# A change to a kernel

A Trainium2 kernel in Tile. Each change is traced through the code before it is run; then its result is given, and at the end why.

## The kernel

This version passes the check below. Parts that the changes do not touch are left out, as marked.

~~~python
from contextlib import ExitStack
import concourse.bass as bass
import concourse.tile as tile
from concourse import mybir
from concourse.masks import make_identity
from concourse._compat import with_exitstack
FP = mybir.dt.float32
AF = mybir.ActivationFunctionType
ALU = mybir.AluOpType
AX = mybir.AxisListType
PSUM = bass.MemoryType.PSUM
DRAM = bass.MemoryType.DRAM
P = 128
BK = 512
HEAD = 8
GRP = 4
SLOT = 32
KS = 16
I32 = mybir.dt.int32
FR = mybir.dt.float32r
MAX_LOGIT = 75
HI = -4096
def _cuts(n, w):
    return [(s, min(w, n - s)) for s in range(0, n, w)]
# ... lines 25 to 47 left out
):
    nc = tc.nc
    N, C = x.shape
    assert C == P
    HD = wq.shape[0]
    assert HD == C * HEAD
    KC = HD // P
    NG = C // GRP
    rows = _cuts(N, P)
    NT = len(rows)
    NF = N // P
    REM = N - NF * P
    cols = _cuts(N, BK)
    NC = len(cols)
    assert NC <= 6
    EPS = 1e-5
    const = ctx.enter_context(tc.tile_pool(name="const", bufs=1))
    keep = ctx.enter_context(tc.tile_pool(name="keep", bufs=1))
    dram = ctx.enter_context(tc.tile_pool(name="dram", bufs=1, space=DRAM))
    ident = const.tile([P, P], FP, name="ident")
    make_identity(nc, ident)
    ones = const.tile([P, P], FP, name="ones")
    nc.gpsimd.memset(ones, 1.0)
    eps = const.tile([P, 1], FP, name="eps")
    nc.gpsimd.memset(eps, EPS)
    x_sb = keep.tile([P, NT, C], FP, name="x_sb")
    deg = keep.tile([P, NT], FP, name="deg")
    nc.gpsimd.memset(deg, 1.0)
# ... lines 76 to 81 stand in the diff
    rowbase = keep.tile([P, NT], FP, name="rowbase")
    with tc.tile_pool(name="iotas", bufs=1) as ip:
        ri = ip.tile([P, N], I32, name="ri")
        nc.gpsimd.iota(ri, pattern=[[-1, N]], base=N, channel_multiplier=0)
        nc.vector.tensor_copy(revj, ri)
        bi = ip.tile([P, NT], I32, name="bi")
        nc.gpsimd.iota(bi, pattern=[[P, NT]], base=0, channel_multiplier=1)
        nc.vector.tensor_copy(rowbase, bi)
        nc.vector.tensor_scalar_mul(rowbase, rowbase, float(N))
    adj_flat = adj.rearrange("n m -> (n m)").rearrange("(e o) -> e o", o=1)
    def columns(pool, m, sz, t, idx, val):
        k = m.shape[1]
        f = pool.tile([P, k], FP, name="col_f")
        nc.vector.tensor_scalar(f[:sz], m[:sz], -1.0, float(N), ALU.mult, ALU.add)
        nc.vector.tensor_copy(idx[:sz], f[:sz])
        e = pool.tile([P, k], FP, name="ent_f")
        nc.vector.tensor_scalar(
            e[:sz], f[:sz], rowbase[:sz, t : t + 1], float(N * N - 1), ALU.add, ALU.min
        )
        at = pool.tile([P, k], I32, name="ent")
        nc.vector.tensor_copy(at[:sz], e[:sz])
        for i in range(k):
            nc.gpsimd.indirect_dma_start(
                out=val[:sz, i : i + 1],
                out_offset=None,
                in_=adj_flat,
                in_offset=bass.IndirectOffsetOnAxis(ap=at[:sz, i : i + 1], axis=0),
            )
        there = pool.tile([P, k], FP, name="there")
# ... lines 111 to 117 stand in the diff
        m = pool.tile([P, KS], FP, name="key_m")
        for i in range(0, KS, 8):
            if i:
                nc.vector.scalar_tensor_tensor(
                    key[:sz], key[:sz], m[:sz, i - 1 : i], key[:sz], ALU.is_lt, ALU.mult
                )
            nc.vector.max(m[:sz, i : i + 8], key[:sz])
        nc.vector.tensor_copy(last[:sz, t : t + 1], m[:sz, KS - 1 : KS])
        columns(pool, m, sz, t, nbr[:, t], nval[:, t])
    def load_rows(eng, dst, src):
        if NF:
            eng.dma_start(dst[:, :NF], src[: NF * P].rearrange("(t p) c -> p t c", p=P))
        if REM:
            eng.dma_start(dst[:REM, NF], src[NF * P :])
    def store_rows(eng, dst, src):
        if NF:
            eng.dma_start(dst[: NF * P].rearrange("(t p) c -> p t c", p=P), src[:, :NF])
        if REM:
            eng.dma_start(dst[NF * P :], src[:REM, NF])
    load_rows(nc.sync, x_sb, x)
    def row_of(pool, src, name):
        r = pool.tile([1, src.shape[0]], FP, name=name)
        nc.sync.dma_start(r, src.rearrange("(o c) -> o c", o=1))
        return r
    def column_of(pool, src, name):
        r = pool.tile([src.shape[0], 1], FP, name=name)
        nc.sync.dma_start(r, src.rearrange("(c o) -> c o", o=1))
        return r
    def transposed(pool, work, ps, src, name):
        r, c = src.shape
        nr, ncc = r // P, c // P
        nat = work.tile([P, nr, c], FP, name=f"{name}_nat", tag="w_nat")
        nc.sync.dma_start(nat, src.rearrange("(t p) c -> p t c", p=P))
        dst = pool.tile([P, ncc, r], FP, name=name)
# ... lines 152 to 160 left out
    def norm_relu(pool, ps, name):
# ... lines 162 to 165 left out
        for t, (_, sz) in enumerate(rows):
# ... lines 167 to 172 left out
        for t, (_, sz) in enumerate(rows):
# ... lines 174 to 178 left out
        for t0, tw in _cuts(NT, 4):
            pt = ps.tile([P, BK], FP, name="ln_ps", tag="tr")
            s0 = rows[t0][0]
# ... lines 182 to 189 left out
    with ExitStack() as ph:
        lp = ph.enter_context(tc.tile_pool(name="l0", bufs=1))
        ap = ph.enter_context(tc.tile_pool(name="l0_adj", bufs=3))
        tp = ph.enter_context(tc.tile_pool(name="l0_adjT", bufs=3))
        ps = ph.enter_context(tc.tile_pool(name="l0_ps", bufs=4, space=PSUM))
        pm = ph.enter_context(tc.tile_pool(name="l0_pm", bufs=2, space=PSUM))
# ... lines 196 to 198 left out
        for t, (r0, sz) in enumerate(rows):
# ... lines 200 to 202 left out
            at = tp.tile([P, NT, P], FP, name="a_tr")
            for m0, mw in _cuts(NT, 4):
                pt = ps.tile([P, 4, P], FP, name="a_ps", tag="tr")
                whole = sum(rows[m0 + m][1] == P for m in range(mw))
# ... lines 207 to 215 left out
                    nc.scalar.copy(at[:REM, NF, :sz], pt[:REM, whole, :sz])
            store_rows(nc.gpsimd, adjT[:, r0 : r0 + sz], at[:, :, :sz])
        h, hT = norm_relu(lp, ps, "0")
        dinv = lp.tile([P, NT], FP, name="dinv")
        nc.scalar.activation(dinv, deg, AF.Sqrt)
        nc.vector.tensor_scalar_add(dinv, dinv, 1e-8)
        nc.vector.reciprocal(dinv, dinv)
        fc = lp.tile([P, NT, C], FP, name="fc")
        for t, (r0, sz) in enumerate(rows):
            pf = pm.tile([P, C], FP, name="fc_ps", tag="mm")
            nc.tensor.matmul(pf[:sz], hT[:, r0 : r0 + sz], w0_sb, start=True, stop=False)
            nc.tensor.matmul(pf[:sz], ones[0:1, :sz], b0_sb, start=False, stop=True)
            nc.vector.tensor_scalar_mul(fc[:sz, t], pf[:sz], dinv[:sz, t : t + 1])
        for t, (r0, sz) in enumerate(rows):
            at = tp.tile([P, NT, P], FP, name="a_tr")
            load_rows(nc.sync, at[:, :, :sz], adjT[:, r0 : r0 + sz])
            po = pm.tile([P, C], FP, name="l0_o", tag="mm")
            for m, (_, mz) in enumerate(rows):
                nc.tensor.matmul(
                    po[:sz], at[:mz, m, :sz], fc[:mz, m], start=m == 0, stop=m == NT - 1
                )
            nc.vector.scalar_tensor_tensor(
                x_sb[:sz, t], po[:sz], dinv[:sz, t : t + 1], x_sb[:sz, t], ALU.mult, ALU.add
            )
    VW = HEAD + 1
    q_c = dram.tile([P, N + 1, HEAD], FP, name="q_c")
    k_c = dram.tile([P, N + 1, HEAD], FP, name="k_c")
    v_c = dram.tile([P, N + 1, VW], FP, name="v_c")
# ... lines 244 to 251 stand in the diff
            return [(0, n, sh, r)]
        return [(0, P - sh, sh, r), (P - sh, n, 0, r + 1)]
    def from_heads(eng, dst, src, d, t0, nt, n=P):
        for p0, p1, c, r in runs(d, t0, n):
            eng.dma_start(dst[p0:p1], src[c : c + p1 - p0, r : r + nt])
# ... lines 257 to 265 stand in the diff
        op = ph.enter_context(tc.tile_pool(name="l1o", bufs=2))
        ps = ph.enter_context(tc.tile_pool(name="l1p_ps", bufs=2, space=PSUM))
        pm = ph.enter_context(tc.tile_pool(name="l1p_pm", bufs=6, space=PSUM))
        def by_head(src, name, bound=None):
            nat = wk_pool.tile([P, KC, C], FP, name=f"{name}_nat", tag="w_nat")
            nc.sync.dma_start(nat, src.rearrange("(t p) c -> p t c", p=P))
            if bound is not None:
                sq = wk_pool.tile([P, KC, C], FP, name="sq")
                n2 = wk_pool.tile([P, KC], FP, name="n2")
                nc.vector.tensor_tensor(sq, nat, nat, ALU.mult)
                nc.vector.reduce_sum(n2, sq, axis=AX.X)
                nc.vector.tensor_reduce(bound, n2, axis=AX.X, op=ALU.max)
            dst = lp.tile([P, HEAD, C], FP, name=name)
            for i0, iw in _cuts(KC, 4):
                pt = ps.tile([P, BK], FP, name="w_ps", tag="tr")
                for i in range(iw):
                    nc.tensor.transpose(pt[:, i * P : (i + 1) * P], nat[:, i0 + i], ident)
                c0, cw = i0 * P // HEAD, iw * P // HEAD
                nc.vector.tensor_copy(
                    dst[:, :, c0 : c0 + cw],
                    pt[:, : iw * P].rearrange("p (c h) -> p h c", h=HEAD),
                )
            return dst
        wT = [
            by_head(w, f"wT{i}", top[:, i : i + 1] if i < 2 else None)
            for i, w in enumerate((wq, wk, wv))
        ]
        _, hT = norm_relu(lp, ps, "1")
        zero = lp.tile([P, VW], FP, name="zero")
        nc.gpsimd.memset(zero, 0.0)
        for dst in (q_c, k_c, v_c):
            nc.sync.dma_start(dst[:, N], zero[:, : dst.shape[2]])
        for c0, cw in cols:
            for i, (dst, wd) in enumerate(((q_c, HEAD), (k_c, HEAD), (v_c, VW))):
                ot = op.tile([P, BK, wd], FP, name=f"qkv{i}")
                if i == 2:
                    nc.gpsimd.memset(ot[:, :, HEAD:], 1.0)
                for e in range(HEAD):
                    pq = pm.tile([P, BK], FP, name="qkv_ps", tag="mm")
                    nc.tensor.matmul(
                        pq[:, :cw], wT[i][:, e], hT[:, c0 : c0 + cw], start=True, stop=True
                    )
                    scale = 0.5 * C**-0.5 if i == 0 else 1.0
                    if e % 2:
                        nc.scalar.mul(ot[:, :cw, e], pq[:, :cw], scale)
# ... lines 311 to 333 stand in the diff
                    f[e].bitcast(I32), raw.bitcast(I32), HI, None, ALU.bitwise_and
                )
# ... lines 336 to 527 stand in the diff
        g_l = ph.enter_context(tc.tile_pool(name="l1g_l", bufs=1, space=PSUM))
        g_t = ph.enter_context(tc.tile_pool(name="l1g_t", bufs=1, space=PSUM))
        g_o = ph.enter_context(tc.tile_pool(name="l1g_o", bufs=1, space=PSUM))
        q_f = dram.tile([N, P, HEAD], FP, name="q_f")
# ... lines 532 to 559 stand in the diff
            for r0, sz in rows:
                for src, dst in ((q_c, q_f), (k_c, k_f), (v_c, v_f)):
                    b = gw.tile([P, P, src.shape[2]], FP, name="bounce", tag="b")
                    nc.sync.dma_start(b[:, :sz], src[:, r0 : r0 + sz])
                    nc.sync.dma_start(dst[r0 : r0 + sz].rearrange("r c h -> c r h"), b[:, :sz])
        def flat(src):
            return src.rearrange("r c h -> (r c) h")
        with tc.For_i(0, heads) as d:
            nat = []
            for src in (q_f, k_f, v_f):
                a = gp.tile([P, NT, src.shape[2]], FP, name=f"g_nat{len(nat)}")
                f = flat(src)[bass.ds(d * N, N)]
                load_rows(nc.sync, a, f)
                nat.append(a)
            q, k, v = nat
            kT = gp.tile([HEAD, N], FP, name="g_kT")
            for t, (r0, sz) in enumerate(rows):
                pt = g_t.tile([P, BK], FP, name="g_tr", tag="tr")
                nc.tensor.transpose(pt[:HEAD, :sz], k[:sz, t], ident[:sz, :sz])
                nc.vector.tensor_copy(kT[:, r0 : r0 + sz], pt[:HEAD, :sz])
            o = gp.tile([P, NT, HEAD], FP, name="g_o")
            for t, (r0, sz) in enumerate(rows):
                an = gw.tile([P, N], FP, name="g_adj")
                nc.sync.dma_start(an[:sz], adj[r0 : r0 + sz])
                pt = g_t.tile([P, BK], FP, name="g_tr", tag="tr")
                nc.tensor.transpose(pt[:HEAD, :sz], q[:sz, t], ident[:sz, :sz])
                qT = gw.tile([HEAD, P], FP, name="g_qT")
                nc.vector.tensor_copy(qT[:, :sz], pt[:HEAD, :sz])
                pl = g_l.tile([P, NC, BK], FP, name="g_l")
                for c, (c0, cw) in enumerate(cols):
                    nc.tensor.matmul(
                        pl[:sz, c, :cw], qT[:, :sz], kT[:, c0 : c0 + cw], start=True, stop=True
                    )
                    nc.vector.tensor_tensor(
                        an[:sz, c0 : c0 + cw], an[:sz, c0 : c0 + cw], pl[:sz, c, :cw], ALU.add
                    )
                mx = gw.tile([P, 1], FP, name="g_mx")
                nc.vector.tensor_reduce(mx[:sz], an[:sz], axis=AX.X, op=ALU.max)
                nc.vector.tensor_scalar_mul(mx[:sz], mx[:sz], -2.0)
                nc.scalar.activation(an[:sz], an[:sz], AF.Exp, bias=mx[:sz], scale=2.0)
                po = g_o.tile([P, VW], FP, name="g_acc")
                for m, (m0, mz) in enumerate(rows):
                    pt = g_t.tile([P, BK], FP, name="g_tr", tag="tr")
                    nc.tensor.transpose(
                        pt[:mz, :sz], an[:sz, m0 : m0 + mz], ident[:sz, :sz]
                    )
                    pT = gw.tile([P, P], FP, name="g_pT")
                    nc.vector.tensor_copy(pT[:mz, :sz], pt[:mz, :sz])
                    nc.tensor.matmul(
                        po[:sz], pT[:mz, :sz], v[:mz, m], start=m == 0, stop=m == NT - 1
                    )
                rs = gw.tile([P, 1], FP, name="g_rs")
                nc.vector.reciprocal(rs[:sz], po[:sz, HEAD:])
                nc.vector.tensor_scalar_mul(o[:sz, t], po[:sz, :HEAD], rs[:sz])
            store_rows(nc.sync, flat(o_f)[bass.ds(d * N, N)], o)
        with tc.For_i(0, once):
            for r0, sz in rows:
# ... lines 617 to 645 stand in the diff
        ap = ph.enter_context(tc.tile_pool(name="l2_adj", bufs=4))
        ps = ph.enter_context(tc.tile_pool(name="l2_ps", bufs=2, space=PSUM))
        wnT = transposed(lp, wk_pool, ps, wn2, "wnT")
        wcT = transposed(lp, wk_pool, ps, wc2, "wcT")
        bias = column_of(lp, bn2, "bn2_sb")
        bc_sb = column_of(lp, bc2, "bc2_sb")
        g_sb = column_of(lp, gamma, "g_sb")
        be_sb = column_of(lp, beta, "be_sb")
        nc.vector.tensor_tensor(bias, bias, bc_sb, ALU.add)
        h, hT = norm_relu(lp, ps, "2")
        di = lp.tile([P, NT], FP, name="di")
        nc.vector.tensor_scalar(di, deg, 0.0, None, ALU.is_equal)
        nc.vector.tensor_tensor(di, di, deg, ALU.add)
        nc.vector.reciprocal(di, di)
        diB = lp.tile([P, N], FP, name="diB")
        for t, (r0, sz) in enumerate(rows):
            dg = lp.tile([P, P], FP, name="dg", tag="dg", bufs=2)
            nc.vector.tensor_scalar_mul(dg[:sz, :sz], ident[:sz, :sz], di[:sz, t : t + 1])
            pd = ps.tile([P, BK], FP, name="d_ps", tag="tr")
            nc.tensor.matmul(pd[:, :sz], ones[:sz], dg[:sz, :sz], start=True, stop=True)
            nc.scalar.copy(diB[:, r0 : r0 + sz], pd[:, :sz])
        ag = lp.tile([C, N], FP, name="ag")
        with tc.tile_pool(name="l2_pa", bufs=1, space=PSUM) as pa:
            pg = pa.tile([C, NC, BK], FP, name="pg")
            for t, (r0, sz) in enumerate(rows):
                a = ap.tile([P, N], FP, name="a2")
                nc.sync.dma_start(a[:sz], adj[r0 : r0 + sz])
# ... lines 673 to 708 left out
    with ExitStack() as ph:
        lp = ph.enter_context(tc.tile_pool(name="l3", bufs=1))
# ... lines 711 to 717 left out
        with tc.tile_pool(name="l3w", bufs=1) as wk_pool, tc.tile_pool(
            name="l3_pw", bufs=4, space=PSUM
        ) as ps, tc.tile_pool(name="l3_tab", bufs=4) as tp:
# ... lines 721 to 742 left out
        def gated(pool, t, sz, idx, val, k):
            g = pool.tile([P, k, 2 * C], FP, name="g")
            for i in range(k):
                nc.gpsimd.indirect_dma_start(
                    out=g[:sz, i],
                    out_offset=None,
                    in_=gate_d,
                    in_offset=bass.IndirectOffsetOnAxis(ap=idx[:sz, i : i + 1], axis=0),
# ... lines 751 to 763 left out
        with tc.tile_pool(name="l3_more", bufs=2) as mp, tc.tile_pool(
            name="l3_mps", bufs=1, space=PSUM
        ) as ps:
# ... lines 767 to 777 left out
            with tc.For_i(0, rounds):
                for t, (r0, sz) in enumerate(rows):
                    key = mp.tile([P, N], FP, name="key")
# ... lines 781 to 799 left out
        gp = ph.enter_context(tc.tile_pool(name="l3_g", bufs=4))
        sm = ph.enter_context(tc.tile_pool(name="l3_sm", bufs=2))
        ps = ph.enter_context(tc.tile_pool(name="l3_ps", bufs=3, space=PSUM))
        pm = ph.enter_context(tc.tile_pool(name="l3_pm", bufs=3, space=PSUM))
        for t, (r0, sz) in enumerate(rows):
            z = gated(gp, t, sz, nbr[:, t], nval[:, t], KS)
            pu = ps.tile([C, P], FP, name="sup_ps")
# ... lines 807 to 813 left out
            po = pm.tile([P, C], FP, name="l3_o")
# ... lines 815 to 847 left out
~~~

## The check

Each version is built for the chip and then run in the instruction-level simulator with its race detector on. The run must end, and the outputs must be finite and agree with the reference within bounds. A version can fail by a data race, a semaphore race, a deadlock, NaN or inf, wrong values, a read of memory that it has not written, or a refusal by the build. The simulator fills memory that was never written with NaN and refuses most reads of bytes that still belong to an earlier tile. Tile gives a tile its slot at its first write; tiles of one tag take their slots in the order in which the code first writes them, while other ready work may be reordered; a deadlock over slots is found when the kernel is built.

## Change 1, to the kernel above

~~~diff
--- before.py
+++ after.py
@@ -76,6 +76,7 @@
     adjT = dram.tile([N, N], FP, name="adjT")
     nbr = keep.tile([P, NT, KS], I32, name="nbr")
     nval = keep.tile([P, NT, KS], FP, name="nval")
+    nc.gpsimd.memset(nval, 0.0)
     last = keep.tile([P, NT], FP, name="last")
     nc.gpsimd.memset(last, 0.0)
     revj = keep.tile([P, N], FP, name="revj")
@@ -111,7 +112,7 @@
         nc.vector.tensor_scalar(there[:sz], m[:sz], 0.0, None, ALU.is_gt)
         nc.vector.tensor_tensor(val[:sz], val[:sz], there[:sz], ALU.mult)
     def neighbours(pool, big, t, sz, a):
-        key = big.tile([P, N], FP, name="key")
+        key = big.tile([P, N], FP, name="key", tag="big")
         nc.vector.scalar_tensor_tensor(
             key[:sz], a[:sz], 0.0, revj[:sz], ALU.not_equal, ALU.mult
         )
@@ -244,8 +245,10 @@
     o_c = dram.tile([P, N, HEAD], FP, name="o_c")
     KW = NF * P + P
     VT = GRP * NT * VW
-    kT_d = dram.tile([NG, P, KW], FP, name="kT_d")
-    v_d = dram.tile([NG, P, VT + GRP * SLOT], FP, name="v_d")
+    q_n = dram.tile([N, C, HEAD], FP, name="q_n")
+    kv_n = dram.tile([N + 1, C, 2 * HEAD], FP, name="kv_n")
+    more_n = dram.tile([N, C, VW], FP, name="more_n")
+    o_g = dram.tile([NG, P, GRP * NT * VW], FP, name="o_g")
     def runs(d, t0, n=P):
         sh, r = d * N % P, d * N // P + t0
         if sh + n <= P:
@@ -257,9 +260,9 @@
     def to_heads(eng, dst, src, d, t0, nt, n=P):
         for p0, p1, c, r in runs(d, t0, n):
             eng.dma_start(dst[c : c + p1 - p0, r : r + nt], src[p0:p1])
-    top = keep.tile([P, 3], FP, name="top")
-    amax = keep.tile([P, NT], FP, name="amax")
-    nc.gpsimd.memset(amax, 0.0)
+    top = keep.tile([P, 4], FP, name="top")
+    x1_d = dram.tile([N, C], FP, name="x1_d")
+    store_rows(nc.sync, x1_d, x_sb)
     with ExitStack() as ph:
         lp = ph.enter_context(tc.tile_pool(name="l1p", bufs=1))
         wk_pool = ph.enter_context(tc.tile_pool(name="l1w", bufs=2))
@@ -311,23 +314,48 @@
                     else:
                         nc.vector.tensor_scalar_mul(ot[:, :cw, e], pq[:, :cw], scale)
                 nc.sync.dma_start(dst[:, c0 : c0 + cw], ot[:, :cw])
+    def load_wo(lp, wk_pool, ps, tag):
+        wo_nat = wk_pool.tile([P, HD], FP, name="wo_nat", tag=tag)
+        nc.sync.dma_start(wo_nat, wo)
+        wo_h = wo_nat.rearrange("p (c k) -> p k c", k=HEAD)
+        woT = lp.tile([P, HEAD, C], FP, name="woT")
+        for k0, kw in _cuts(HEAD, 4):
+            pt = ps.tile([P, 4, C], FP, name="wo_ps", tag="tr")
+            for k in range(kw):
+                nc.tensor.transpose(pt[:, k], wo_h[:, k0 + k], ident)
+            nc.vector.tensor_copy(woT[:, k0 : k0 + kw], pt[:, :kw])
+        return woT
+    def project_out(op, ps, woT, t):
+        r0, sz = rows[t]
+        o = op.tile([P, P, HEAD], FP, name="o_cr", tag="tmp")
+        nc.sync.dma_start(o[:, :sz], o_c[:, r0 : r0 + sz])
+        yield
+        po = ps.tile([P, C], FP, name="l1_o", tag="tr")
+        for k in range(HEAD):
+            nc.tensor.matmul(
+                po[:sz], o[:, :sz, k], woT[:, k], start=k == 0, stop=k == HEAD - 1
+            )
+        nc.vector.tensor_tensor(x_sb[:sz, t], x_sb[:sz, t], po[:sz], ALU.add)
+        yield
+    NB = -(-N // BK)
+    BW = -(-N // NB // 2) * 2
+    blocks = _cuts(N, BW)
+    CH = 3
     with ExitStack() as ph:
-        nat = ph.enter_context(tc.tile_pool(name="l1_nat", bufs=1))
-        atp = ph.enter_context(tc.tile_pool(name="l1_atp", bufs=NF + 2))
-        arp = ph.enter_context(tc.tile_pool(name="l1_arp", bufs=2))
+        lp = ph.enter_context(tc.tile_pool(name="l1_c", bufs=1))
+        knp = ph.enter_context(tc.tile_pool(name="l1_kn", bufs=1))
         kp = ph.enter_context(tc.tile_pool(name="l1_k", bufs=2))
-        knp = ph.enter_context(tc.tile_pool(name="l1_kn", bufs=1))
-        vp = ph.enter_context(tc.tile_pool(name="l1_v", bufs=2))
-        qp = ph.enter_context(tc.tile_pool(name="l1_q", bufs=2))
-        lg = ph.enter_context(tc.tile_pool(name="l1_lg", bufs=5))
+        lg = ph.enter_context(tc.tile_pool(name="l1_lg", bufs=4))
+        big = ph.enter_context(tc.tile_pool(name="l1_big", bufs=3))
+        tm = ph.enter_context(tc.tile_pool(name="l1_tm", bufs=2))
         sm = ph.enter_context(tc.tile_pool(name="l1_sm", bufs=2))
-        ps_l = ph.enter_context(tc.tile_pool(name="l1_psl", bufs=3, space=PSUM))
+        ps_l = ph.enter_context(tc.tile_pool(name="l1_psl", bufs=2, space=PSUM))
         ps_o = ph.enter_context(tc.tile_pool(name="l1_pso", bufs=1, space=PSUM))
         ps_t = ph.enter_context(tc.tile_pool(name="l1_pst", bufs=1, space=PSUM))
-        LAG = 3
-        BY_POOL = (2, 5, 8, 12, 15, 18)
-        def split(raw, nt, name, his, los):
-            four = knp.tile([P, nt, GRP, 4, HEAD], FP, name=name)
+        LAG = 2
+        HT = 12
+        def split(raw, his, los):
+            four = knp.tile([P, HT, GRP, 4, HEAD], FP, name="four")[:, : raw.shape[2]]
             f = [four[:, :, :, e].rearrange("p t i k -> p i t k") for e in range(4)]
             for e in his:
                 nc.vector.tensor_scalar(
@@ -336,192 +364,279 @@
             for e in los:
                 nc.gpsimd.tensor_tensor(f[e], raw, f[his[0]], ALU.subtract)
             return four
-        def first_kv(g):
-            raw = knp.tile([P, GRP, NT, HEAD], FP, name="k_raw")
-            v = vp.tile([P, VT + GRP * SLOT], FP, name="v")
+        def prepare(g, got):
+            kraw = knp.tile([P, GRP, NT, HEAD], FP, name="k_raw")
+            qraw = knp.tile([P, GRP, NT, HEAD], FP, name="q_raw")
+            v = kp.tile([P, VT + GRP * SLOT], FP, name="v")
             rest = v[:, VT:].rearrange("p (i k) -> p i k", i=GRP)
             nc.gpsimd.memset(rest, 0.0)
             vm = v[:, :VT].rearrange("p (i t k) -> p i t k", i=GRP, k=VW)
             for i in range(GRP):
                 d = g * GRP + i
-                from_heads(nc.sync, raw[:, i], k_c, d, 0, NT)
+                from_heads(nc.sync, kraw[:, i], k_c, d, 0, NT)
+                from_heads(nc.sync, qraw[:, i], q_c, d, 0, NT)
                 from_heads(nc.sync, vm[:, i], v_c, d, 0, NT)
                 if REM:
                     o = rest[SLOT * i : SLOT * i + REM, i : i + 1, :VW]
                     from_heads(nc.sync, o, v_c, d, NF, 1, REM)
-            nc.sync.dma_start(v_d[g], v)
-            four = split(raw, NT, "k_four", (0, 1), (2, 3))
+            yield
             kT = kp.tile([P, KW], FR, name="kT")
+            qT = kp.tile([P, N], FR, name="qT")
+            got.append((kT, qT, v))
             nc.gpsimd.memset(kT[:, NF * P :].bitcast(FP), 0.0)
+            for raw, his, los, dst in ((kraw, (0, 1), (2, 3), kT), (qraw, (0, 2), (1, 3), qT)):
+                for m0, mw in _cuts(NT, 4):
+                    if m0 % HT == 0:
+                        four = split(raw[:, :, m0 : min(NT, m0 + HT)], his, los)
+                        yield
+                    pt = ps_t.tile([P, BK], FP, name="f_ps", tag="tr")
+                    for m in range(mw):
+                        mz = rows[m0 + m][1]
+                        nc.tensor.transpose(
+                            pt[:, m * P : m * P + mz],
+                            four[:mz, m0 % HT + m].rearrange("p i e k -> p (i e k)"),
+                            ident[:mz, :mz],
+                        )
+                    w = min(NF - m0, mw) * P
+                    if dst is qT:
+                        w = min(N - m0 * P, mw * P)
+                    nc.vector.tensor_copy(dst[:, m0 * P : m0 * P + w], pt[:, :w])
+                    if dst is kT and w < mw * P:
+                        for i in range(GRP):
+                            b = slice(SLOT * i, SLOT * (i + 1))
+                            o = NF * P + SLOT * i
+                            nc.vector.tensor_copy(kT[b, o : o + REM], pt[b, w : w + REM])
+                    yield
+        def sums(g, oT):
+            ro = lp.tile([P, NT, GRP, VW], FP, name="o_raw")
             for m0, mw in _cuts(NT, 4):
-                pt = ps_t.tile([P, BK], FP, name="k_ps", tag="tr")
+                pt = ps_t.tile([P, 4, GRP, SLOT], FP, name="o_ps", tag="tr")
                 for m in range(mw):
-                    mz = rows[m0 + m][1]
+                    r0, mz = rows[m0 + m]
                     nc.tensor.transpose(
-                        pt[:, m * P : m * P + mz],
-                        four[:mz, m0 + m].rearrange("p i e k -> p (i e k)"),
-                        ident[:mz, :mz],
+                        pt[:mz, m].rearrange("p i k -> p (i k)"), oT[:, r0 : r0 + mz], ident
                     )
                 w = min(NF - m0, mw)
-                nc.vector.tensor_copy(kT[:, m0 * P : (m0 + w) * P], pt[:, : w * P])
+                nc.vector.tensor_copy(ro[:, m0 : m0 + w], pt[:, :w, :, :VW])
                 if w < mw:
-                    for i in range(GRP):
-                        b = slice(SLOT * i, SLOT * (i + 1))
-                        o = NF * P + SLOT * i
-                        nc.vector.tensor_copy(kT[b, o : o + REM], pt[b, w * P : w * P + REM])
-            nc.sync.dma_start(kT_d[g], kT.bitcast(FP))
-            return kT, v
-        def next_kv(g):
-            kT = kp.tile([P, KW], FR, name="kT")
-            nc.sync.dma_start(kT.bitcast(FP), kT_d[g])
-            v = vp.tile([P, VT + GRP * SLOT], FP, name="v")
-            nc.sync.dma_start(v, v_d[g])
-            return kT, v
-        def load_group(g, b0_, sub):
-            kT, v = first_kv(g) if b0_ == 0 else next_kv(g)
-            nt = len(sub)
-            raw = qp.tile([P, GRP, nt, HEAD], FP, name="q_raw")
+                    nc.vector.tensor_copy(ro[:REM, NF], pt[:REM, w, :, :VW])
+                yield
+            flat = ro.rearrange("p t i k -> p (t i k)")
+            w = NF * GRP * VW
+            nc.sync.dma_start(o_g[g, :, :w], flat[:, :w])
+            if REM:
+                nc.sync.dma_start(o_g[g, :REM, w:], flat[:REM, w:])
+            yield
+        def by_node(g):
+            w = GRP * NT * HEAD
+            raws = big.tile([P, 2 * w + GRP * NT * VW], FP, name="n_raw", tag="big")
+            raw = [
+                raws[:, o : o + w].rearrange("p (i t k) -> p i t k", i=GRP, t=NT) for o in (0, w)
+            ]
+            vr = raws[:, 2 * w :].rearrange("p (i t k) -> p i t k", i=GRP, t=NT)
             for i in range(GRP):
-                from_heads(nc.sync, raw[:, i], q_c, g * GRP + i, b0_ // P, nt)
-            four = split(raw, nt, "q_four", (0, 2), (1, 3))
-            qT = qp.tile([P, BK], FR, name="qT")
-            pt = ps_t.tile([P, BK], FP, name="q_ps", tag="tr")
-            w = 0
-            for j, (_, sz) in enumerate(sub):
-                nc.tensor.transpose(
-                    pt[:, j * P : j * P + sz],
-                    four[:sz, j].rearrange("p i e k -> p (i e k)"),
-                    ident[:sz, :sz],
-                )
-                w += sz
-            nc.vector.tensor_copy(qT[:, :w], pt[:, :w])
-            return kT, v, qT
-        def attend(group, bw, at, at_rest):
-            kT, v, qT = group
-            acc = ps_o.tile([P, BK], FP, name="acc")
-            waiting = []
-            last_t = NF if REM else NF - 1
-            def times_values():
-                t, p = waiting.pop(0)
+                d = g * GRP + i
+                from_heads(nc.sync, raw[0][:, i], k_c, d, 0, NT)
+                from_heads(nc.sync, raw[1][:, i], q_c, d, 0, NT)
+                from_heads(nc.sync, vr[:, i], v_c, d, 0, NT)
+            yield
+            kv = lp.tile([P, NT, GRP, 2, HEAD], FP, name="n_kv")
+            qn = lp.tile([P, NT, GRP, HEAD], FP, name="n_q")
+            for dst, src in (
+                (kv[:, :, :, 0], raw[0]),
+                (kv[:, :, :, 1], vr[:, :, :, :HEAD]),
+                (qn, raw[1]),
+            ):
+                nc.gpsimd.tensor_copy(dst, src.rearrange("p i t k -> p t i k"))
+                yield
+            hs = slice(g * GRP, (g + 1) * GRP)
+            store_rows(
+                nc.sync,
+                kv_n[:N, hs].rearrange("n i k -> n (i k)"),
+                kv.rearrange("p t i e k -> p t (i e k)"),
+            )
+            store_rows(
+                nc.sync, q_n[:, hs].rearrange("n i k -> n (i k)"), qn.rearrange("p t i k -> p t (i k)")
+            )
+            yield
+        def search(t):
+            r0, sz = rows[t]
+            a = big.tile([P, N], FP, name="an", tag="big")
+            nc.sync.dma_start(a[:sz], adj[r0 : r0 + sz])
+            yield
+            neighbours(sm, big, t, sz, a)
+            yield
+        def from_neighbours(t):
+            r0, sz = rows[t]
+            q = tm.tile([P, C, HEAD], FP, name="c_q", tag="c_q", bufs=1)
+            nc.sync.dma_start(q[:sz], q_n[r0 : r0 + sz])
+            w = sm.tile([P, KS], FP, name="c_w")
+            nc.scalar.activation(w[:sz], nval[:sz, t], AF.Exp, scale=2.0)
+            nc.vector.tensor_scalar_add(w[:sz], w[:sz], -1.0)
+            acc = lp.tile([P, C, VW], FP, name="c_acc")
+            nc.gpsimd.memset(acc, 0.0)
+            S = 2
+            for s0 in range(0, KS, S):
+                kv = big.tile([P, S, C, 2, HEAD], FP, name="c_kv", tag="big")
+                for e in range(S):
+                    nc.gpsimd.indirect_dma_start(
+                        out=kv[:sz, e].rearrange("p c e k -> p (c e k)"),
+                        out_offset=None,
+                        in_=kv_n.rearrange("n c k -> n (c k)"),
+                        in_offset=bass.IndirectOffsetOnAxis(
+                            ap=nbr[:sz, t, s0 + e : s0 + e + 1], axis=0
+                        ),
+                    )
+                yield
+                c = sm.tile([P, S, C], FP, name="c_c")
+                for e in range(S):
+                    z = tm.tile([P, C, HEAD], FP, name="c_z", tag="tmp")
+                    nc.vector.tensor_tensor(z[:sz], kv[:sz, e, :, 0], q[:sz], ALU.mult)
+                    yield
+                    nc.vector.reduce_sum(c[:sz, e], z[:sz], axis=AX.X)
+                    yield
+                nc.scalar.activation(c[:sz], c[:sz], AF.Exp, scale=2.0)
+                yield
+                nc.vector.tensor_tensor(
+                    c[:sz], c[:sz], w[:sz, s0 : s0 + S, None].to_broadcast([sz, S, C]), ALU.mult
+                )
+                for e in range(S):
+                    z = tm.tile([P, C, HEAD], FP, name="c_z", tag="tmp")
+                    nc.vector.tensor_tensor(
+                        z[:sz],
+                        kv[:sz, e, :, 1],
+                        c[:sz, e, :, None].to_broadcast([sz, C, HEAD]),
+                        ALU.mult,
+                    )
+                    yield
+                    nc.vector.tensor_tensor(
+                        acc[:sz, :, :HEAD], acc[:sz, :, :HEAD], z[:sz], ALU.add
+                    )
+                    nc.vector.tensor_tensor(
+                        acc[:sz, :, HEAD], acc[:sz, :, HEAD], c[:sz, e], ALU.add
+                    )
+                    yield
+            nc.sync.dma_start(more_n[r0 : r0 + sz], acc[:sz])
+            yield
+        def normalise(g):
+            w = GRP * VW
+            ro = tm.tile([P, NT, GRP, VW], FP, name="r_raw", tag="tmp")
+            co = tm.tile([P, NT, GRP, VW], FP, name="r_more", tag="c_q", bufs=1)
+            flat = ro.rearrange("p t i k -> p (t i k)")
+            nc.sync.dma_start(flat[:, : NF * w], o_g[g, :, : NF * w])
+            if REM:
+                nc.sync.dma_start(flat[:REM, NF * w :], o_g[g, :REM, NF * w :])
+            hs = slice(g * GRP, (g + 1) * GRP)
+            load_rows(
+                nc.sync,
+                co.rearrange("p t i k -> p t (i k)"),
+                more_n[:, hs].rearrange("n i k -> n (i k)"),
+            )
+            yield
+            rs = sm.tile([P, NT, GRP], FP, name="r_rs")
+            on = lp.tile([P, GRP, NT, HEAD], FP, name="r_on")
+            for t0, nt, sz in ((0, NF, P), (NF, 1, REM)):
+                if not (nt and sz):
+                    continue
+                ts = slice(t0, t0 + nt)
+                nc.vector.tensor_tensor(ro[:sz, ts], ro[:sz, ts], co[:sz, ts], ALU.add)
+                nc.vector.reciprocal(rs[:sz, ts], ro[:sz, ts, :, HEAD])
+                nc.vector.tensor_tensor(
+                    on[:sz, :, ts].rearrange("p i t k -> p t i k"),
+                    ro[:sz, ts, :, :HEAD],
+                    rs[:sz, ts, :, None].to_broadcast([sz, nt, GRP, HEAD]),
+                    ALU.mult,
+                )
                 for i in range(GRP):
-                    o = (i * NT + t) * VW if t < NF else VT + SLOT * i
+                    to_heads(nc.sync, o_c, on[:sz, i, ts], g * GRP + i, t0, nt, sz)
+                yield
+        woT = load_wo(lp, big, ps_t, "big")
+        z = lp.tile([C, 2 * HEAD], FP, name="kv_z")
+        nc.gpsimd.memset(z, 0.0)
+        nc.sync.dma_start(kv_n[N], z)
+        beside = [(search(t), -1) for t in range(NT)]
+        beside += [(by_node(g), -1) for g in range(NG)]
+        beside += [(from_neighbours(t), -1) for t in range(NT)]
+        done = 0
+        for t, (r0, sz) in enumerate(rows):
+            need = min((((r0 + sz) * P - 1) // N) // GRP, NG - 1)
+            while done <= need:
+                beside.append((normalise(done), done))
+                done += 1
+            beside.append((project_out(tm, ps_t, woT, t), need))
+        def step(summed):
+            while beside and beside[0][1] < summed:
+                try:
+                    next(beside[0][0])
+                    return
+                except StopIteration:
+                    beside.pop(0)
+        def run(gen):
+            for _ in gen:
+                pass
+        items = [(t, i) for t in range(NF) for i in range(GRP)] + ([(NF, 0)] if REM else [])
+        chunks = [items[o : o + CH] for o, _ in _cuts(len(items), CH)]
+        last_t = items[-1][0]
+        def times_values(waiting, acc, v, bw):
+            chunk, p = waiting.pop(0)
+            for e, (t, i) in enumerate(chunk):
+                for j in [i] if t < NF else range(GRP):
+                    o = (j * NT + t) * VW if t < NF else VT + SLOT * j
                     nc.tensor.matmul(
-                        acc[SLOT * i : SLOT * (i + 1), :bw],
+                        acc[SLOT * j : SLOT * (j + 1), :bw],
                         v[:, o : o + SLOT],
-                        p[:, i if t < NF else 0, :bw],
+                        p[:, e, :bw],
                         start=t == 0,
                         stop=t == last_t,
                     )
-            for t in range(NF):
-                p = lg.tile([P, GRP, BK], FP, name="p")
-                for u in range(GRP // 2):
-                    s = ps_l.tile([P, 2, BK], FP, name="sT")
-                    for e in range(2):
-                        b = slice(SLOT * (2 * u + e), SLOT * (2 * u + e + 1))
+        got = []
+        run(prepare(0, got))
+        for g in range(NG):
+            kT, qT, v = got[-1]
+            oT_new = kp.tile([P, N], FP, name="oT", bufs=1)
+            soon = []
+            if g:
+                soon.append(sums_of_last)
+            if g + 1 < NG:
+                soon.append(prepare(g + 1, got))
+            n = 0
+            for b0_, bw in blocks:
+                acc = ps_o.tile([P, BK], FP, name="acc")
+                waiting = []
+                for chunk in chunks:
+                    s = ps_l.tile([P, CH, BK], FP, name="sT")
+                    for e, (t, i) in enumerate(chunk):
+                        b = slice(SLOT * i, SLOT * (i + 1)) if t < NF else slice(0, P)
                         nc.tensor.matmul(
                             s[:, e, :bw],
                             kT[b, t * P : (t + 1) * P],
-                            qT[b, :bw],
+                            qT[b, b0_ : b0_ + bw],
                             start=True,
                             stop=True,
                         )
-                    pu = p[:, 2 * u : 2 * u + 2, :bw]
-                    if t in BY_POOL:
-                        nc.scalar.activation(pu, s[:, :, :bw], AF.Exp, scale=2.0)
+                    p = lg.tile([P, CH, BW], FP, name="p")
+                    k = len(chunk)
+                    nc.scalar.activation(p[:, :k, :bw], s[:, :k, :bw], AF.Exp, scale=2.0)
+                    waiting.append((chunk, p))
+                    if len(waiting) > LAG:
+                        times_values(waiting, acc, v, bw)
+                    n += 1
+                    if n % 4 == 0 and soon:
+                        try:
+                            next(soon[0])
+                        except StopIteration:
+                            soon.pop(0)
                     else:
-                        nc.vector.tensor_tensor(
-                            pu,
-                            s[:, :, :bw],
-                            at[t][:, None, :bw].to_broadcast([P, 2, bw]),
-                            ALU.add,
-                        )
-                if t in BY_POOL:
-                    nc.gpsimd.tensor_tensor(
-                        p[:, :, :bw],
-                        p[:, :, :bw],
-                        at[t][:, None, :bw].to_broadcast([P, GRP, bw]),
-                        ALU.mult,
-                    )
-                else:
-                    nc.scalar.activation(p[:, :, :bw], p[:, :, :bw], AF.Exp, scale=2.0)
-                waiting.append((t, p))
-                while len(waiting) > LAG:
-                    times_values()
-            if REM:
-                s = ps_l.tile([P, 2, BK], FP, name="sT")
-                nc.tensor.matmul(
-                    s[:, 0, :bw], kT[:, NF * P :], qT[:, :bw], start=True, stop=True
-                )
-                p = lg.tile([P, GRP, BK], FP, name="p")
-                nc.vector.tensor_tensor(p[:, 0, :bw], s[:, 0, :bw], at_rest[:, :bw], ALU.add)
-                nc.scalar.activation(p[:, 0, :bw], p[:, 0, :bw], AF.Exp, scale=2.0)
-                waiting.append((NF, p))
-            while waiting:
-                times_values()
-            return acc
-        def normalise(g, sub, bw, acc):
-            oT = sm.tile([P, BK], FP, name="oT")
-            nc.vector.tensor_copy(oT[:, :bw], acc[:, :bw])
-            pt = ps_t.tile([P, BK // P, GRP, SLOT], FP, name="o_ps", tag="tr")
-            on = sm.tile([P, GRP, BK // P, HEAD], FP, name="on")
-            rs = sm.tile([P, BK // P, GRP], FP, name="rs")
-            for j, (r0, sz) in enumerate(sub):
-                nc.tensor.transpose(
-                    pt[:sz, j].rearrange("p i k -> p (i k)"),
-                    oT[:, j * P : j * P + sz],
-                    ident,
-                )
-            whole = sum(sz == P for _, sz in sub)
-            for j0, nj, sz in ((0, whole, P), (whole, len(sub) - whole, REM)):
-                if not nj:
-                    continue
-                js = slice(j0, j0 + nj)
-                nc.vector.reciprocal(rs[:sz, js], pt[:sz, js, :, HEAD])
-                nc.vector.tensor_tensor(
-                    on[:sz, :, js].rearrange("p i j k -> p j i k"),
-                    pt[:sz, js, :, :HEAD],
-                    rs[:sz, js, :, None].to_broadcast([sz, nj, GRP, HEAD]),
-                    ALU.mult,
-                )
-                for i in range(GRP):
-                    to_heads(
-                        nc.sync, o_c, on[:sz, i, js], g * GRP + i, sub[j0][0] // P, nj, sz
-                    )
-        step = 0
-        for b0_, bw in cols:
-            sub = [(r0, sz) for r0, sz in rows if b0_ <= r0 < b0_ + bw]
-            at = []
-            for t in range(NF):
-                a = atp.tile([P, BK], FP, name="at")
-                nc.sync.dma_start(a[:, :bw], adjT[t * P : (t + 1) * P, b0_ : b0_ + bw])
-                if t in BY_POOL:
-                    nc.scalar.activation(a[:, :bw], a[:, :bw], AF.Exp, scale=2.0)
-                at.append(a)
-            at_rest = None
-            if REM:
-                at_rest = arp.tile([P, BK], FP, name="at_rest")
-                nc.gpsimd.memset(at_rest, 0.0)
-                for i in range(GRP):
-                    nc.sync.dma_start(
-                        at_rest[SLOT * i : SLOT * i + REM, :bw], adjT[NF * P :, b0_ : b0_ + bw]
-                    )
-            group = load_group(0, b0_, sub)
-            for g in range(NG):
-                if g + 1 < NG:
-                    after = load_group(g + 1, b0_, sub)
-                acc = attend(group, bw, at, at_rest)
-                normalise(g, sub, bw, acc)
-                group = after
-                if step % 8 == 4 and step // 8 < NT:
-                    r0, sz = rows[step // 8]
-                    a = nat.tile([P, N], FP, name="an")
-                    nc.sync.dma_start(a[:sz], adj[r0 : r0 + sz])
-                    nc.vector.tensor_reduce(
-                        amax[:sz, r0 // P : r0 // P + 1], a[:sz], axis=AX.X, op=ALU.max,
-                        apply_absolute_value=True,
-                    )
-                    neighbours(sm, nat, r0 // P, sz, a)
-                step += 1
+                        step(g)
+                while waiting:
+                    times_values(waiting, acc, v, bw)
+                nc.vector.tensor_copy(oT_new[:, b0_ : b0_ + bw], acc[:, :bw])
+            for gen in soon:
+                run(gen)
+            sums_of_last = sums(g, oT_new)
+        run(sums_of_last)
+        for gen, _ in beside:
+            run(gen)
     with ExitStack() as ph:
         gp = ph.enter_context(tc.tile_pool(name="l1g", bufs=1))
         gw = ph.enter_context(tc.tile_pool(name="l1g_w", bufs=2))
@@ -532,28 +647,36 @@
         k_f = dram.tile([N, P, HEAD], FP, name="k_f")
         v_f = dram.tile([N, P, VW], FP, name="v_f")
         o_f = dram.tile([N, P, HEAD], FP, name="o_f")
-        nc.vector.tensor_reduce(
-            top[:, 2:3], amax, axis=AX.X, op=ALU.max, apply_absolute_value=True
-        )
+        vals = nval.rearrange("p t k -> p (t k)")
+        nc.vector.tensor_reduce(top[:, 2:3], vals, axis=AX.X, op=ALU.max)
+        nc.vector.tensor_reduce(top[:, 3:4], vals, axis=AX.X, op=ALU.min)
+        nc.vector.tensor_scalar_mul(top[:, 3:4], top[:, 3:4], -1.0)
+        more_than = gp.tile([P, 1], FP, name="more_than")
+        nc.vector.tensor_reduce(more_than, last, axis=AX.X, op=ALU.max)
+        nc.vector.tensor_tensor(top[:, 3:4], top[:, 3:4], more_than, ALU.max)
         pt = g_t.tile([P, BK], FP, name="g_tr", tag="tr")
-        nc.tensor.transpose(pt[:3, :P], top, ident)
-        t3 = gp.tile([3, 1], FP, name="top3")
-        nc.vector.tensor_reduce(t3, pt[:3, :P], axis=AX.X, op=ALU.max)
+        nc.tensor.transpose(pt[:4, :P], top, ident)
+        t4 = gp.tile([4, 1], FP, name="top4")
+        nc.vector.tensor_reduce(t4, pt[:4, :P], axis=AX.X, op=ALU.max)
         pt = g_t.tile([P, BK], FP, name="g_tr", tag="tr")
-        nc.tensor.transpose(pt[:1, :3], t3, ident[:3, :3])
-        bnd = gp.tile([1, 4], FP, name="bound")
-        nc.vector.tensor_copy(bnd[:, :3], pt[:1, :3])
-        nc.vector.tensor_tensor(bnd[:, 3:], bnd[:, 0:1], bnd[:, 1:2], ALU.mult)
-        nc.scalar.activation(bnd[:, 3:], bnd[:, 3:], AF.Sqrt)
+        nc.tensor.transpose(pt[:1, :4], t4, ident[:4, :4])
+        bnd = gp.tile([1, 6], FP, name="bound")
+        nc.vector.tensor_copy(bnd[:, :4], pt[:1, :4])
+        nc.vector.tensor_tensor(bnd[:, 4:5], bnd[:, 0:1], bnd[:, 1:2], ALU.mult)
+        nc.scalar.activation(bnd[:, 4:5], bnd[:, 4:5], AF.Sqrt)
         nc.vector.tensor_scalar(
             bnd[:, 2:3], bnd[:, 2:3], -2.0, float(MAX_LOGIT), ALU.mult, ALU.add
         )
         nc.vector.scalar_tensor_tensor(
-            bnd[:, 3:], bnd[:, 3:], HEAD * C * C**-0.5, bnd[:, 2:3], ALU.mult, ALU.is_le
+            bnd[:, 4:5], bnd[:, 4:5], HEAD * C * C**-0.5, bnd[:, 2:3], ALU.mult, ALU.is_le
         )
+        nc.vector.tensor_scalar(bnd[:, 5:6], bnd[:, 3:4], 0.0, None, ALU.is_le)
+        nc.vector.tensor_tensor(bnd[:, 4:5], bnd[:, 4:5], bnd[:, 5:6], ALU.mult)
         flag = gp.tile([1, 2], I32, name="flag")
-        nc.vector.tensor_scalar(flag[:, 0:1], bnd[:, 3:], -1.0, 1.0, ALU.mult, ALU.add)
-        nc.vector.tensor_scalar(flag[:, 1:2], bnd[:, 3:], -float(C), float(C), ALU.mult, ALU.add)
+        nc.vector.tensor_scalar(flag[:, 0:1], bnd[:, 4:5], -1.0, 1.0, ALU.mult, ALU.add)
+        nc.vector.tensor_scalar(
+            flag[:, 1:2], bnd[:, 4:5], -float(C), float(C), ALU.mult, ALU.add
+        )
         once = nc.values_load(flag[:, 0:1], min_val=0, max_val=1)
         heads = nc.values_load(flag[:, 1:2], min_val=0, max_val=C)
         with tc.For_i(0, once):
@@ -617,29 +740,11 @@
                 b = gw.tile([P, P, HEAD], FP, name="bounce", tag="b")
                 nc.sync.dma_start(b[:, :sz], o_f[r0 : r0 + sz].rearrange("r c h -> c r h"))
                 nc.sync.dma_start(o_c[:, r0 : r0 + sz], b[:, :sz])
-    with ExitStack() as ph:
-        lp = ph.enter_context(tc.tile_pool(name="l1q", bufs=1))
-        op = ph.enter_context(tc.tile_pool(name="l1qo", bufs=3))
-        ps = ph.enter_context(tc.tile_pool(name="l1q_ps", bufs=2, space=PSUM))
-        pm = ph.enter_context(tc.tile_pool(name="l1q_pm", bufs=4, space=PSUM))
-        wo_nat = lp.tile([P, HD], FP, name="wo_nat")
-        nc.sync.dma_start(wo_nat, wo)
-        wo_h = wo_nat.rearrange("p (c k) -> p k c", k=HEAD)
-        woT = lp.tile([P, HEAD, C], FP, name="woT")
-        for k0, kw in _cuts(HEAD, 4):
-            pt = ps.tile([P, 4, C], FP, name="wo_ps", tag="tr")
-            for k in range(kw):
-                nc.tensor.transpose(pt[:, k], wo_h[:, k0 + k], ident)
-            nc.vector.tensor_copy(woT[:, k0 : k0 + kw], pt[:, :kw])
-        for t, (r0, sz) in enumerate(rows):
-            o = op.tile([P, P, HEAD], FP, name="o_cr")
-            nc.sync.dma_start(o[:, :sz], o_c[:, r0 : r0 + sz])
-            po = pm.tile([P, C], FP, name="l1_o", tag="mm")
-            for k in range(HEAD):
-                nc.tensor.matmul(
-                    po[:sz], o[:, :sz, k], woT[:, k], start=k == 0, stop=k == HEAD - 1
-                )
-            nc.vector.tensor_tensor(x_sb[:sz, t], x_sb[:sz, t], po[:sz], ALU.add)
+            load_rows(nc.sync, x_sb, x1_d)
+            woT = load_wo(gp, gp, g_t, "wo")
+            for t in range(NT):
+                for _ in project_out(gw, g_t, woT, t):
+                    pass
     with ExitStack() as ph:
         lp = ph.enter_context(tc.tile_pool(name="l2", bufs=1))
         wk_pool = ph.enter_context(tc.tile_pool(name="l2w", bufs=2))
~~~

### Trace

1. Hunks in order.
   - `nval` gets a memset, and `key` joins tag "big".
   - DRAM tiles `kT_d` and `v_d` go; `q_n`, `kv_n`, `more_n` and `o_g` come.
   - `top` grows to 4 columns, `amax` goes, and `x1_d` keeps a copy of `x_sb`.
   - `load_wo` and `project_out` become helpers, the latter a generator.
   - The attention phase is rewritten with pools `l1_c`, `kn`, `k`, `lg`, `big`, `tm`, `sm` and PSUM pools `psl`, `pso`, `pst`. Its generators are `prepare`, `sums`, `by_node`, `search`, `from_neighbours` and `normalise`, driven by `soon` and `step`.
   - The bound is computed from `nval` and `last`. The fallback loop reloads `x_sb` and projects again, and the old projection phase goes.

2. Size. N is not printed. `assert NC <= 6` gives N <= 3072, and slices `SLOT * i + REM` need REM <= 32. The removed `BY_POOL` runs to t=18, which suggests NF >= 19. N = 2708 is taken as an assumed example: NF=21, REM=20, NT=22, NB=6, BW=452, six blocks (the last 448). There are 4*21+1=85 items and 29 chunks, the last holding one item.

3. PSUM. `sT` is [P,3,512] fp32, 3 banks times 2 = 6; `acc` 1; tag "tr" 1. The total is 8. Each matmul output `s[:, e, :bw]` stays in its own bank. The fallback has `g_l` 6, `g_t` 1 and `g_o` 1, also 8.

4. SBUF in bytes per partition.
   - keep: 11264+10832+2*1408+about 300 = 25212.
   - `l1_c`: 4096+64+3168+5632+2816+4608+2816 = 23200.
   - `l1_kn`: 2816+2816+6144 = 11776.
   - `l1_k`: 2*(3680+11264+10832)+10832 = 62384.
   - `lg`: 4*5424 = 21696.
   - `big`: the largest is `c_kv` at 2*128*16*4 = 16384, times 3 = 49152.
   - `tm`: 2*4096+4096 = 12288.
   - `sm`: about 3520.
   
   The sum is 209228, plus const of about 1100, or 210328. The Trainium skill's SBUF page leaves about 208 KiB = 212992 after the descriptor scratch. It fits narrowly, subject to hidden constants.

5. Does `oT` with `bufs=1` lock? Group g first writes `oT_new` at the end of block 0, chunk 29. The old tile's readers are the transposes in `sums`, one batch per `next`, with `_cuts(22,4)` giving 6. `next(soon[0])` runs at n=4,8,12,16,20,24, so the sixth batch is issued at n=24, before n=29. No cycle arises here.

6. Do `kT`, `qT` and `v` turn over safely? `prepare(g+1)` runs in group g and takes the slots of g-1. The last reads of g-1 were drained by `while waiting`. `got[-1]` is bound before `prepare(g+1)` appends. Each "tr" tile is written and emptied between two yields. `four` is replaced at m0=12, after the reads for m0=0,4,8, and at q's m0=0, after k's reads for m0=12,16,20. These hold.

7. Matmuls. `acc` uses a separate quadrant per j, each started once at t==0 and ended at t=21. The 32 columns from `v` beyond 9 are finite. The remainder rows of `rest` outside REM are zero, so exp(0) there adds nothing. `kT` and `qT` are both FR with even widths. These operands are legal.

8. Neighbour part. `by_node` stores into `kv_n[:N]` and `q_n`, and row N is zeroed by `nc.sync.dma_start(kv_n[N], z)`. All 22 searches and 32 `by_node` generators stand before `from_neighbours` in `beside`, a FIFO list, so their writes precede those reads in program order. A missing neighbour has weight exp(0)-1=0.

9. Who writes `o_g[g]` before `normalise(g)` reads it? The writer is `nc.sync.dma_start(o_g[g, :, :w], flat[:, :w])` in `sums(g)`, its seventh `next`. At the end of group g, `sums_of_last = sums(g, oT_new)` only creates the generator. It advances in group g+1 at n=4,8,...,28. The gate is `beside[0][1] < summed`, called as `step(g)`. In group g+1 this is `step(g+1)`, and `normalise(g)` carries g, so g < g+1 admits it already at n=1. Does the queue ever stand there so early?

10. Count of steps. `search`: 2*22=44. `by_node`: 5*32=160. `from_neighbours`: per pair 1+4+1+4=10, times 8, plus 1 = 81; times 22 = 1782. The total before the first `normalise` is 1986. A StopIteration inside `step` pops and continues, costing nothing.

11. Supply. A group has 6*29=174 chunks. `soon` takes 8 for `sums` (7 yields and the stop) and 18 for `prepare` (1+2*(2+6) yields and the stop), leaving 148; group 0 has 156. After groups 0 to 12: 156+12*148=1932. Group 13 spends 54 more to finish the neighbours. Then `normalise` 0..12 costs 39 and `project_out` t=0..7 (need up to 12) costs 16, in all 109 of 148. By then `sums(12)` is long complete. The queue now stands at `normalise(13)`, held because 13 < 13 is false.

12. Group 14, n=1: `n % 4 == 0` is false, so `step(14)` runs. 13 < 14 holds, and `normalise(13)` issues `flat[:, : NF * w]` from `o_g[13]`. `sums(13)` has not taken its first step; its store comes at n=28. The dependency tracking follows program order, so the later store waits for this load rather than the reverse. The DRAM bytes of `o_g[13]` were never written and hold NaN. If the load itself is not refused, at n=2 `ro + co`, `reciprocal` and the product carry NaN into `on`, then `o_c`, then `x_sb`. The same happens at each later group once the queue is caught up.

13. Dependence on N. For N=2048 there are about 88 chunks a group, over 32 groups about 2800 against 1488 preliminary steps, so the queue still catches up. Only a small N would leave all `normalise` work to the final drain after `run(sums_of_last)`. The removed pool schedule points away from that.

14. Remaining places. The bound reads `nval`, fully memset, and `last`. `top` columns 0..3 are all written. The fallback reads `x1_d`, stored before attention. No fault shows there.

15. Weighing: the gate opens before the sums exist. This fixed program order does not depend on scheduling. No earlier refusal was found; the SBUF margin is the second risk. The expected first symptom is NaN from unwritten `o_g`, with a reported unwritten read as the neighbouring classification.

Verdict before the run: it produces NaN or inf (chance of passing: 14 in 100).

### Result

The version produced NaN or inf.

~~~text
NonfiniteError: o_g_1867 has 96768 nan elements, 100%
~~~

## Trying a fix

Step 12 found this fault. `o_g_1867` is its `o_g`, and 96768 = 128 * 21 * 36: exactly the `flat[:, : NF * w]` load for NF=21, wholly unwritten. Its cause is `step(g)` admitting `normalise(g - 1)` before `sums(g - 1)` has stored; the gate must lag one group.

~~~diff
--- before.py
+++ after.py
@@ -628,5 +628,5 @@
                             soon.pop(0)
                     else:
-                        step(g)
+                        step(max(g - 1, 0))
                 while waiting:
                     times_values(waiting, acc, v, bw)
~~~

In group g the gate now admits at most `normalise(g - 2)`, whose `sums` was run out before group g began. The `max` keeps items tagged -1 running in group 0, and `normalise(0)` waits for group 2. The final drain follows `run(sums_of_last)`, so late items stay safe. No tile grows. The remaining risk is a fault hidden behind the NaN: wrong values in the neighbour part, a race, or the fallback loop. Chance of passing: 82 in 100.

The patched version passed the check.

The run confirms the cure in the simulator (the patched version was not run on a chip). The try's "the gate must lag one group" is too strong: a gate opened after the seventh `next` of `sums`, at n = 28 of the same group, would also do. The patch adds that much more order than needed and gives up the chance to run `normalise(g - 1)` late in group g. Group 0 keeps its side work.

## Why change 1 failed

Tile's dependencies follow program order, so a load traced before the only store gets no edge that could make it wait for that store. Creating a generator traces nothing; only its `next` calls do. Before the change, `normalise` took `acc` straight from `attend(group, bw, at, at_rest)` in the same pass, with no DRAM tile between.

A chip would be harmed too: the load would take whatever DRAM held, giving wrong attention outputs (not run).

The trace in hindsight. The forecast was right. Steps 9 to 12 decided it, and their gate, order and counts hold. A recount at step 2's N gives the same figures: 1986 preliminary steps, 148 side steps a group and 156 in group 0 put the catch-up in group 13.

Step 2 assumed N = 2708. The message confirms NF = 21 but does not fix REM. Step 4's space total rested on that and on left-out constants; the patched version, with the same pools, passes, which settles the space and `oT` slot doubts. The failure itself settles step 13's doubt whether N is large enough for the queue to catch up.

To carry over. Where a change interleaves generators by a gate, check that the gate opens only after the producer's body has run to its store, not after the generator was created; count the steps to see whether the consumer's queue ever reaches the gate.
